# A change to a kernel

A Trainium2 kernel in Tile for eight cores. Each change is traced through the code before it is run; then its result is given, and at the end why.

## The inputs

From the reference program:

~~~python
kernel_name = 'mk_decoder_postln_d1_seqx_r4_f4fd8a'
~~~

The reference program's inputs, by name, type and shape, before any split over the cores:

~~~text
x: bfloat16 [4, 512, 512]
fside_BxS2xS2_0: bfloat16 [4, 512, 512]
ctx_1024: bfloat16 [4, 512, 256]
L0_attn_Wqkv: bfloat16 [512, 1536]
L0_attn_bqkv: bfloat16 [1536]
L0_attn_Wo: bfloat16 [512, 512]
L0_attn_bo: bfloat16 [512]
L0_ffn_gate_w: bfloat16 [16, 512]
L0_ffn_expert_bias: bfloat16 [16]
L0_ffn_w1: bfloat16 [16, 512, 352]
L0_ffn_w2: bfloat16 [16, 352, 512]
L0_ffn_w3: bfloat16 [16, 512, 352]
L0_ffn_sw1: bfloat16 [512, 704]
L0_ffn_sw2: bfloat16 [704, 512]
L0_ffn_sw3: bfloat16 [512, 704]
~~~

## The kernel

This version passes the check below.

~~~python
import numpy as np
import concourse.bass as bass
from concourse import mybir
from concourse.dve_ops import TENSOR_MUL_SAT
from concourse.masks import make_identity
BF = mybir.dt.bfloat16
F32 = mybir.dt.float32
F16 = mybir.dt.float16
OP = mybir.AluOpType
AF = mybir.ActivationFunctionType
AX = mybir.AxisListType
MAGIC = 1536.0
EPS_Q = 1e-6
FMAX = 3.4028234e38
GROUPS = [list(range(8))]
def input_shard_spec():
    b = ("core_a", "core_b")
    return {"x": (b, None, None), "fside_BxS2xS2_0": (b, None, None), "ctx_1024": (b, None, None)}
class K:
    def __init__(self, tc, ins, outs):
        self.tc, self.nc, self.ins, self.out = tc, tc.nc, ins, outs[0]
        self.n = 0
    def ps(self, shape, dt=F32, tag="ps", bufs=None):
        self.n += 1
        kw = {} if bufs is None else {"bufs": bufs}
        return self.psum.tile(shape, dt, tag=tag, name=f"ps{self.n}", **kw)
    def t(self, shape, dt, name, bufs=None, tag=None):
        self.n += 1
        kw = {} if bufs is None else {"bufs": bufs}
        return self.pool.tile(shape, dt, name=f"{name}_{self.n}", tag=tag or f"{name}_{self.n}", **kw)
    def copy(self, out, in_, eng):
        if eng == "v":
            self.nc.vector.tensor_copy(out, in_)
        else:
            self.nc.scalar.activation(out, in_, AF.Copy)
    def ag(self, o, i):
        tc = self.tc
        with tc.collective(replica_groups=GROUPS, shared_outs=[o], sems=1) as cc:
            (recv,) = cc.sems
            inc = cc.remote_dma_broadcast_einops(o, i, remote_sem=recv, repeat="R p f -> S p R f")
            cc.wait_inc(recv, 16, acquire=[o])
def kernel(tc, ins, outs):
    nc = tc.nc
    k = K(tc, ins, outs)
    V, S, G, T = nc.vector, nc.scalar, nc.gpsimd, nc.tensor
    out = outs[0]
    import ml_dtypes
    pp = np.arange(128)[:, None]
    ii = np.arange(128)[None, :]
    hm01 = np.zeros((2, 128, 2, 128), np.float32)
    hmneg = np.zeros((2, 128, 2, 128), np.float32)
    for h in range(2):
        own, oth = pp <= ii, pp <= ii + h - 1
        hm01[h] = np.stack([own, oth], 1)
        hmneg[h] = np.where(np.stack([own.T, oth.T], 1), 0.0, -30000.0)
    hm = np.stack([hm01, hmneg], 1).astype(ml_dtypes.bfloat16)
    mask_d = nc.inline_tensor(hm, name="cmask")
    cst_b = np.concatenate([np.broadcast_to(np.arange(256)[None], (128, 256)), (pp < ii)], 1)
    cstb_d = nc.inline_tensor(cst_b.astype(ml_dtypes.bfloat16), name="cstb")
    cst_f = np.concatenate([pp + 128 * np.arange(8)[None], np.broadcast_to(-2.4e-7 * np.arange(16)[None], (128, 16))], 1)
    cstf_d = nc.inline_tensor(cst_f.astype(np.float32), name="cstf")
    pid = nc.sync.partition_id()
    par = pid % 2
    order = tc.manual_schedule(engines={mybir.EngineType.PE, mybir.EngineType.SP})
    with order, tc.sbuf_pool(name="sb", bufs=1) as pool:
        k.pool = pool
        psA = tc.psum_pool(name="psA", bufs=2)
        k.psum = psA.__enter__()
        ps2 = lambda shape, dt=F32: k.ps(shape, dt, "s2", 3)
        t, ps = k.t, k.ps
        xk = t([128, 4, 512], BF, "xk", tag="xk")
        xv = ins["x"].rearrange("b (t p two) d -> (b two) p t d", two=2, p=128)
        nc.sync.dma_start(out=xk[:, 0:2, :], in_=xv[bass.ds(par, 1)].rearrange("o p t d -> p (o t) d"))
        nc.sync.dma_start(out=xk[:, 2:4, :], in_=xv[bass.ds(1 - par, 1)].rearrange("o p t d -> p (o t) d"))
        xo = xk[:, 0:2, :]
        wqkv = t([128, 4, 1536], BF, "wqkv", tag="T16")
        wq_v = ins["L0_attn_Wqkv"][:].rearrange("(c p) n -> p c n", p=128)
        for c in range(3):
            nc.sync.dma_start(out=wqkv[:, :, 512 * c : 512 * c + 512], in_=wq_v[:, :, 512 * c : 512 * c + 512])
        b12 = t([12, 128], BF, "b12")
        nc.scalar.dma_start(out=b12[:], in_=ins["L0_attn_bqkv"][:].rearrange("(c p) -> c p", p=128))
        bv = t([1, 512], BF, "bv")
        nc.scalar.dma_start(out=bv[:], in_=ins["L0_attn_bqkv"][1024:1536].rearrange("(o n) -> o n", o=1))
        bo = t([1, 512], BF, "bo")
        nc.scalar.dma_start(out=bo[:], in_=ins["L0_attn_bo"][:].rearrange("(o n) -> o n", o=1))
        mask = t([128, 2, 2, 128], BF, "mask")
        nc.sync.dma_start(out=mask[:], in_=mask_d[bass.ds(par, 1)].rearrange("o m p a n -> p (o m) a n"))
        wo = t([128, 4, 512], BF, "wo", tag="T4d")
        nc.sync.dma_start(out=wo[:], in_=ins["L0_attn_Wo"][:].rearrange("(c p) n -> p c n", p=128))
        w1q = t([128, 4, 512], BF, "w1q", tag="w1q")
        nc.sync.dma_start(out=w1q[:], in_=ins["fside_BxS2xS2_0"][0].rearrange("(c p) n -> p c n", p=128))
        w2q = t([128, 4, 256], BF, "w2q")
        nc.sync.dma_start(out=w2q[:], in_=ins["ctx_1024"][0].rearrange("(c p) n -> p c n", p=128))
        pair0 = nc.vector.partition_id() // 2 * 2
        gw = t([16, 512], BF, "gw")
        nc.scalar.dma_start(out=gw[:], in_=ins["L0_ffn_gate_w"][:])
        cstb = t([128, 384], BF, "cstb")
        nc.scalar.dma_start(out=cstb[:], in_=cstb_d[:])
        cstf = t([128, 24], F32, "cstf")
        nc.scalar.dma_start(out=cstf[:], in_=cstf_d[:])
        iota, triu, slotid = cstb[:, 0:256], cstb[:, 256:384], cstf[:, 0:8]
        eb = t([1, 16], BF, "eb")
        nc.scalar.dma_start(out=eb[:], in_=ins["L0_ffn_expert_bias"][:].rearrange("(o n) -> o n", o=1))
        SW1 = t([128, 4, 704], BF, "SW1")
        SW3 = t([128, 4, 704], BF, "SW3")
        SW2 = t([128, 6, 512], BF, "SW2")
        nc.sync.dma_start(out=SW1[:], in_=ins["L0_ffn_sw1"][:].rearrange("(c p) n -> p c n", p=128))
        nc.sync.dma_start(out=SW3[:], in_=ins["L0_ffn_sw3"][:].rearrange("(c p) n -> p c n", p=128))
        nc.sync.dma_start(out=SW2[:, 0:5, :], in_=ins["L0_ffn_sw2"][0:640, :].rearrange("(c p) n -> p c n", p=128))
        nc.sync.dma_start(out=SW2[0:64, 5, :], in_=ins["L0_ffn_sw2"][640:704, :])
        W1, W3 = {}, {}
        W2 = t([128, 8, 3, 512], BF, "W2", tag="W2")
        G.memset(W2[0:32, :, 2, :], 0.0)
        def load_w13(e, gate=None):
            W1[e] = t([128, 4, 352], BF, "W1", bufs=12, tag="W1")
            W3[e] = t([128, 4, 352], BF, "W3", bufs=12, tag="W3")
            if gate is not None:
                V.tensor_copy(W1[e][0:1, 0, 0:1], gate)
            nc.sync.dma_start(out=W1[e][:], in_=ins["L0_ffn_w1"][e].rearrange("(c p) i -> p c i", p=128))
            nc.sync.dma_start(out=W3[e][:], in_=ins["L0_ffn_w3"][e].rearrange("(c p) i -> p c i", p=128))
        def load_w2(e):
            nc.sync.dma_start(out=W2[:, e % 8, 0:2, :], in_=ins["L0_ffn_w2"][e][0:256, :].rearrange("(c p) d -> p c d", p=128))
            nc.sync.dma_start(out=W2[32:128, e % 8, 2, :], in_=ins["L0_ffn_w2"][e][256:352, :])
        def load_group(g, gate=None):
            for e in range(4 * g, 4 * g + 4):
                load_w13(e, gate if e == 4 * g else None)
                if g < 2:
                    load_w2(e)
        load_group(0)
        idb = t([128, 128], BF, "idb")
        make_identity(nc, idb[:])
        idf = t([128, 128], F32, "idf")
        make_identity(nc, idf[:])
        idh = t([128, 128], F16, "idh")
        make_identity(nc, idh[:])
        onesr = t([1, 128], BF, "onesr")
        V.memset(onesr[:], 1.0)
        onesf = t([128, 128], F32, "onesf")
        V.memset(onesf[:], 1.0)
        onesb = t([128, 128], BF, "onesb")
        G.memset(onesb[:], 1.0)
        zer = t([128, 128], BF, "zer")
        G.memset(zer[:], 0.0)
        epsln = t([128, 1], F32, "epsln")
        V.memset(epsln[:], 1e-5)
        dmy = t([1, 8], F32, "dmy")
        def act_table(i, func, after):
            S.activation(dmy[0:1, i : i + 1], after, func, scale=0.0)
        magic = t([128, 1], F32, "magic")
        V.memset(magic[:], MAGIC)
        wmx = t([128, 768], BF, "wmx", tag="xqT")
        wab = t([128, 4, 512], BF, "wab", tag="x1")
        U16 = mybir.dt.uint16
        for w_, n, lo in ((w1q, 512, 0), (w2q, 256, 512)):
            V.tensor_scalar(wab[:, :, 0:n].bitcast(U16), w_[:].bitcast(U16), 0x7FFF, None, OP.bitwise_and)
            V.tensor_tensor(wab[:, 0:2, 0:n], wab[:, 0:2, 0:n], wab[:, 2:4, 0:n], OP.max)
            V.tensor_tensor(wmx[:, lo : lo + n], wab[:, 0, 0:n], wab[:, 1, 0:n], OP.max)
        wz = t([128, 512], BF, "wz", tag="wr")
        V.memset(wz[:], 0.0)
        def warm(n, rhs=None, lhsT=None, bank=None):
            if n == 0:
                return
            rhs = wz[:] if rhs is None else rhs
            p_ = k.ps([128, 512], F32, "wm", 1) if bank is None else bank
            for _ in range(n):
                T.matmul(p_[:, 0 : rhs.free_size()], lhsT=idb[:] if lhsT is None else lhsT, rhs=rhs, start=True, stop=True)
        warm(9, lhsT=wz[:, 0:128], bank=ps([128, 512]))
        bT = t([128, 12], F32, "bT")
        p_ = ps([128, 12], BF)
        T.transpose(p_[:], b12[:], idb[0:12, 0:12])
        V.tensor_copy(bT[:], p_[:])
        xT = t([128, 4, 512], BF, "xT", tag="T4b")
        for jj in range(2):
            for c2 in range(2):
                p_ = ps([128, 2, 2, 128], BF)
                for ci in range(2):
                    for j in range(2):
                        c = 2 * c2 + ci
                        T.transpose(p_[:, ci, j, :], xk[:, 2 * jj + j, 128 * c : 128 * c + 128], idb[:])
                k.copy(xT[:, 2 * c2 : 2 * c2 + 2, 256 * jj : 256 * jj + 256], p_[:].rearrange("p c j n -> p c (j n)"), "v" if c2 else "s")
        qT = t([128, 4, 256], BF, "qT", tag="hq0")
        kT = t([128, 4, 512], BF, "kT", tag="T4c")
        va = t([128, 4, 16, 33], BF, "va", tag="T7")
        V.memset(va[:, :, :, 32:33], 1.0)
        sc_q = 1.0 / float(np.sqrt(32.0))
        def qk_proj(c):
            p_ = ps([128, 256])
            for d in range(4):
                T.matmul(p_[:], lhsT=wqkv[:, d, 128 * c : 128 * c + 128], rhs=xT[:, d, 0:256], start=d == 0, stop=d == 3)
            V.tensor_scalar(qT[:, c, :], p_[:], bT[:, c : c + 1], sc_q, OP.add, OP.mult)
            p_ = ps([128, 512])
            for d in range(4):
                T.matmul(p_[:], lhsT=wqkv[:, d, 512 + 128 * c : 512 + 128 * c + 128], rhs=xT[:, d, :], start=d == 0, stop=d == 3)
            if c % 2:
                V.tensor_scalar(kT[:, c, :], p_[:], bT[:, 4 + c : 5 + c], None, OP.add)
            else:
                S.activation(kT[:, c, :], p_[:], AF.Identity, bias=bT[:, 4 + c : 5 + c])
        def v_proj(j):
            p_ = ps([128, 512])
            for d in range(4):
                T.matmul(p_[:], lhsT=xT[:, d, 128 * j : 128 * j + 128], rhs=wqkv[:, d, 1024:1536], start=d == 0, stop=False)
            T.matmul(p_[:], lhsT=onesr[:], rhs=bv[:], start=False, stop=True)
            V.tensor_copy(va[:, j, :, 0:32], p_[:].rearrange("p (h n) -> p h n", h=16))
        ao = t([128, 2, 16, 32], BF, "ao", tag="ao")
        rl = t([128, 2, 16], F32, "rl")
        m01 = mask[:, 0]
        pts = {}
        def scores(c, cc):
            for rp in range(2):
                s_ = ps2([128, 2, 512])
                for ri in range(2):
                    r = 32 * (2 * rp + ri)
                    for a in range(2):
                        T.matmul(s_[:, ri, 256 * a : 256 * a + 256], lhsT=kT[r : r + 32, c, 256 * a : 256 * a + 128], rhs=qT[r : r + 32, c, :], start=True, stop=True)
                pt = t([128, 2, 2, 2, 128], BF, "pt1", bufs=3 if c == 2 else 4, tag="y" if c == 2 else "pt1")
                S.activation(pt[:].rearrange("p r a b n -> p r (a b n)"), s_[:], AF.Exp)
                V.tensor_tensor(pt[:, :, :, 0, :], pt[:, :, :, 0, :], m01.unsqueeze(1).to_broadcast([128, 2, 2, 128]), OP.mult)
                pts[(c, rp)] = pt
        def late(cp):
            for rp in range(2):
                s_ = ps2([128, 2, 2, 2, 128])
                for ri in range(2):
                    r = 32 * (2 * rp + ri)
                    for ci in range(2):
                        for a in range(2):
                            c = 2 * cp + ci
                            T.matmul(s_[:, ri, ci, a, :], lhsT=kT[r : r + 32, c, 256 * a + 128 : 256 * a + 256], rhs=qT[r : r + 32, c, 128:256], start=True, stop=True)
                pt = t([128, 2, 2, 2, 128], BF, "pt2", bufs=3, tag="pt2")
                S.activation(pt[:].rearrange("p r c a n -> p (r c a n)"), s_[:].rearrange("p r c a n -> p (r c a n)"), AF.Exp)
                v = pt[:].rearrange("p r c a n -> p (r c) a n")
                V.tensor_tensor(v, v, m01.unsqueeze(1).to_broadcast([128, 4, 2, 128]), OP.mult)
                pts[("l", cp, rp)] = pt
        def av(cp, fill=0):
            for tt in range(2):
                if fill:
                    warm(fill, bank=ps([128, 512]))
                o_ = ps([128, 8, 33])
                for hh in range(8):
                    ci, rr = hh // 4, hh % 4
                    h = 8 * cp + hh
                    p1, p2 = pts[(2 * cp + ci, rr // 2)], pts[("l", cp, rr // 2)]
                    blocks = [(p1[:, rr % 2, a, tt, :], va[:, 2 * a, h, :]) for a in range(2)]
                    if tt:
                        blocks += [(p2[:, rr % 2, ci, a, :], va[:, 2 * a + 1, h, :]) for a in range(2)]
                    for i, (l_, r_) in enumerate(blocks):
                        T.matmul(o_[:, hh, :], lhsT=l_, rhs=r_, start=i == 0, stop=i == len(blocks) - 1)
                rv_ = rl[:, tt, 8 * cp : 8 * cp + 8]
                V.reciprocal(rv_, o_[:, :, 32])
                V.tensor_tensor(ao[:, tt, 8 * cp : 8 * cp + 8, :], o_[:, :, 0:32], rv_.unsqueeze(2).to_broadcast([128, 8, 32]), OP.mult)
        qk_proj(0)
        qk_proj(1)
        scores(0, 0)
        scores(1, 0)
        v_proj(0)
        v_proj(2)
        late(0)
        v_proj(1)
        v_proj(3)
        qk_proj(2)
        scores(2, 1)
        qk_proj(3)
        scores(3, 1)
        av(0)
        late(1)
        aoT = t([128, 4, 256], BF, "aoT", tag="aoT")
        def ao_flip(c2):
            p_ = ps([128, 2, 2, 128], BF)
            for ci in range(2):
                for j in range(2):
                    T.transpose(p_[:, ci, j, :], ao[:, j].rearrange("p h n -> p (h n)")[:, 128 * (2 * c2 + ci) : 128 * (2 * c2 + ci) + 128], idb[:])
            k.copy(aoT[:, 2 * c2 : 2 * c2 + 2, :], p_[:].rearrange("p c j n -> p c (j n)"), "v")
        ao_flip(0)
        av(1, 3)
        warm(3, bank=ps([128, 512]))
        def attention_true_max():
            for tt in range(2):
                nj = 2 * (tt + 1)
                for h in range(16):
                    c, r = h // 4, 32 * (h % 4)
                    s_ = ps([128, nj, 128])
                    n = 0
                    for jb in range(tt + 1):
                        for a in range(2):
                            T.matmul(s_[:, n, :], lhsT=qT[r : r + 32, c, 128 * tt : 128 * tt + 128], rhs=kT[r : r + 32, c, 256 * a + 128 * jb : 256 * a + 128 * jb + 128], start=True, stop=True)
                            n += 1
                    sm = t([128, 4, 128], F32, "sm", bufs=4, tag="pt1")
                    if tt:
                        V.tensor_copy(sm[:, 0:2, :], s_[:, 0:2, :])
                    V.tensor_tensor(sm[:, nj - 2 : nj, :], s_[:, nj - 2 : nj, :], mask[:, 1], OP.add)
                    nm = t([128, 1], F32, "nm", bufs=2, tag="nm")
                    V.tensor_reduce(nm[:], sm[:, 0:nj, :], AX.XY, OP.max, negate=True)
                    pe = t([128, 4, 128], BF, "pe", bufs=4, tag="pt1")
                    S.activation(pe[:, 0:nj, :], sm[:, 0:nj, :], AF.Exp, bias=nm[:])
                    pt_ = ps([128, 4, 128], BF)
                    for j in range(nj):
                        T.transpose(pt_[:, j, :], pe[:, j, :], idb[:])
                    pt = t([128, 4, 128], BF, "ptf", bufs=3, tag="pt2")
                    V.tensor_copy(pt[:, 0:nj, :], pt_[:, 0:nj, :])
                    o_ = ps([128, 33])
                    for j in range(nj):
                        T.matmul(o_[:], lhsT=pt[:, j, :], rhs=va[:, 2 * (j % 2) + j // 2, h, :], start=j == 0, stop=j == nj - 1)
                    rs = t([128, 1], F32, "rs", bufs=2, tag="rs")
                    V.reciprocal(rs[:], o_[:, 32:33])
                    V.tensor_scalar(ao[:, tt, h, :], o_[:, 0:32], rs[:], None, OP.mult)
        psA.__exit__(None, None, None)
        psB = tc.psum_pool(name="psB", bufs=7)
        k.psum = psB.__enter__()
        flag = t([1, 1], mybir.dt.int32, "flag")
        act_table(0, AF.Sqrt, pts[("l", 1, 1)][0:1, 0, 0, 0, 0:1])
        def layernorm(src, dst, tagn):
            for i in range(2):
                st = t([128, 6], F32, "lnst", bufs=2, tag="lnst")
                mv = t([128, 2], F32, "lnmv", bufs=2, tag="lnmv")
                sd = t([128, 1], F32, "lnsd", bufs=2, tag="lnsd")
                rstd = t([128, 1], F32, "lnr", bufs=2, tag="lnr")
                V.bn_stats(st[:], src[i])
                V.bn_aggr(mv[:], st[:])
                S.activation(sd[:], mv[:, 1:2], AF.Sqrt, bias=epsln[:])
                V.reciprocal(rstd[:], sd[:])
                if i == 0:
                    nmr = t([128, 1], F32, "lnm", bufs=2, tag="lnm")
                    V.scalar_tensor_tensor(nmr[:], mv[:, 0:1], -1.0, rstd[:], OP.mult, OP.mult)
                    S.activation(dst[i], src[i], AF.Identity, bias=nmr[:], scale=rstd[:])
                else:
                    V.tensor_scalar(dst[i], src[i], mv[:, 0:1], rstd[:], OP.subtract, OP.mult)
        def amax_tok(src, nch, dst, cols):
            for i in range(2):
                p_ = ps([128, nch, 128])
                for c in range(nch):
                    T.transpose(p_[:, c, :], src[i][:, 128 * c : 128 * c + 128], idf[:])
                V.tensor_reduce(cols[:, i, :], p_[:], AX.X, OP.max, apply_absolute_value=True)
            V.tensor_tensor(dst, cols[:, 0, :], cols[:, 1, :], OP.max)
        cols1 = t([128, 2, 4], F32, "cols1")
        x1 = t([128, 2, 512], F32, "x1", tag="x1")
        send1 = t([128, 4], F32, "send1")
        def post_attn(early=lambda: None):
            pp_ = [ps([128, 512]) for _ in range(2)]
            for tt in range(2):
                T.matmul(pp_[tt][:], lhsT=idb[:], rhs=xo[:, tt, :], start=True, stop=False)
                T.matmul(pp_[tt][:], lhsT=onesr[:], rhs=bo[:], start=False, stop=False)
            early()
            st = t([128, 2, 6], F32, "pst", bufs=2, tag="pst")
            mv = t([128, 2, 2], F32, "pmv", bufs=2, tag="pmv")
            sd = t([128, 2, 2], F32, "psd", bufs=2, tag="psd")
            nmr = t([128, 1], F32, "lnm", bufs=2, tag="lnm")
            for tt in range(2):
                for c in range(4):
                    T.matmul(pp_[tt][:], lhsT=aoT[:, c, 128 * tt : 128 * tt + 128], rhs=wo[:, c, :], start=False, stop=c == 3)
                V.bn_stats(st[:, tt, :], pp_[tt][:])
                V.bn_aggr(mv[:, tt, :], st[:, tt, :])
                S.activation(sd[:, tt, 0:1], mv[:, tt, 1:2], AF.Sqrt, bias=epsln[:])
                if tt == 0:
                    V.reciprocal(sd[:, 0, 1:2], sd[:, 0, 0:1])
                    V.scalar_tensor_tensor(nmr[:], mv[:, 0, 0:1], -1.0, sd[:, 0, 1:2], OP.mult, OP.mult)
                    S.activation(x1[:, 0, :], pp_[0][:], AF.Identity, bias=nmr[:], scale=sd[:, 0, 1:2])
            V.reciprocal(sd[:, 1, 1:2], sd[:, 1, 0:1])
            V.tensor_scalar(x1[:, 1, :], pp_[1][:], mv[:, 1, 0:1], sd[:, 1, 1:2], OP.subtract, OP.mult)
            amax_tok([x1[:, 0, :], x1[:, 1, :]], 4, send1[:], cols1)
        rwi = t([128, 6], F32, "rwi")
        def early():
            p_ = ps([128, 6, 128], BF)
            for c in range(6):
                T.transpose(p_[:, c, :], wmx[:, 128 * c : 128 * c + 128], idb[:])
            V.tensor_reduce(rwi[:], p_[:], AX.X, OP.max, apply_absolute_value=True)
            ok = t([128, 32], F32, "ok")
            okc = t([128, 1], F32, "okc")
            rlf = rl[:].rearrange("p a h -> p (a h)")
            V.tensor_scalar(ok[:], rlf, 1e20, None, OP.is_lt)
            V.scalar_tensor_tensor(ok[:], rlf, 1e-30, ok[:], OP.is_gt, OP.mult)
            V.tensor_reduce(okc[:], ok[:], AX.X, OP.add)
            okc_.append(okc)
        okc_ = []
        with tc.manual_schedule(engines={mybir.EngineType.DVE, mybir.EngineType.Activation}):
            ao_flip(1)
            post_attn(early)
        rw1, rw2 = rwi[:, 0:4], rwi[:, 4:6]
        okp = ps([1, 1])
        T.matmul(okp[:], lhsT=okc_[0][:], rhs=onesf[:, 0:1], start=True, stop=True)
        V.tensor_scalar(flag[:], okp[:], 4095.5, None, OP.is_lt)
        V.tensor_scalar(rwi[:], rwi[:], EPS_Q, None, OP.max)
        V.reciprocal(rwi[:], rwi[:])
        bad = nc.values_load(flag[0:1, 0:1], engines=[mybir.EngineType.PE, mybir.EngineType.DVE, mybir.EngineType.Activation, mybir.EngineType.Pool, mybir.EngineType.SP], min_val=0, max_val=1)
        with tc.If(bad > 0, preferred_fallthrough_block=False):
            attention_true_max()
            ao_flip(0)
            ao_flip(1)
            post_attn()
        def bcast_row(col, n, eng, tagn="dg"):
            p_ = ps([128, n, 128])
            dg = t([128, 4, 128], F32, tagn, bufs=1, tag=tagn)
            for c in range(0, n, 2):
                if eng is V:
                    V.tensor_tensor(dg[:, c : c + 2, :], idf[:].unsqueeze(1).to_broadcast([128, 2, 128]), col[:, c : c + 2].unsqueeze(2).to_broadcast([128, 2, 128]), OP.mult)
                else:
                    for i in range(c, c + 2):
                        S.activation(dg[:, i, :], idf[:], AF.Copy, scale=col[:, i : i + 1])
                T.matmul(p_[:, c : c + 2, :], lhsT=onesf[:], rhs=dg[:, c : c + 2, :], start=True, stop=True)
            return p_[:].rearrange("p a b -> p (a b)")
        def smooth_quant(xs_in, wq, rw, nd, tagn, send, gate_group, post=None):
            nch = nd // 128
            allm = t([128, 8, nch], F32, f"allm{tagn}")
            k.ag(allm[:], send[:])
            ax = t([128, nch], F32, f"ax{tagn}")
            V.tensor_tensor(ax[:], allm[:, bass.ds(pair0, 1), :].rearrange("p o c -> p (o c)"), allm[:, bass.ds(pair0 + 1, 1), :].rearrange("p o c -> p (o c)"), OP.max)
            raw = t([128, nch], F32, f"raw{tagn}")
            V.scalar_tensor_tensor(raw[:], ax[:], EPS_Q, rw, OP.max, OP.mult)
            sv = t([128, nch], F32, f"sv{tagn}")
            S.activation(sv[:], raw[:], AF.Sqrt)
            V.tensor_scalar(sv[:], sv[:], EPS_Q, None, OP.max)
            rv = t([128, nch], F32, f"rv{tagn}")
            V.reciprocal(rv[:], sv[:])
            s_row = bcast_row(sv, nch, V)
            r_row = bcast_row(rv, nch, S, "dg2")
            load_group(gate_group, allm[0:1, 0, 0:1])
            scales = t([128, 6], F32, f"scl{tagn}")
            xqT = t([128, nch, 2, 128], BF, f"xqT{tagn}", tag="xqT")
            wqT = t([128, nch, 4, 128], BF, f"wqT{tagn}", tag="xk")
            def quant(src, row, idx, dstT, i, feng, nwarm):
                y = t([128, nd], F32, "y", bufs=3, tag="y")
                V.tensor_tensor(y[:], src, row, OP.mult)
                mx = t([128, 1], F32, f"mx{tagn}", bufs=3, tag=f"mx{tagn}")
                V.tensor_reduce(mx[:], y[:], AX.X, OP.max, apply_absolute_value=True)
                V.tensor_scalar(scales[:, idx : idx + 1], mx[:], EPS_Q, 1.0 / 127.0, OP.max, OP.mult)
                inv = t([128, 1], F32, f"inv{tagn}", bufs=3, tag=f"inv{tagn}")
                V.reciprocal(inv[:], scales[:, idx : idx + 1])
                q = t([128, nd], F16, "q", bufs=3, tag="q")
                S.activation(q[:], y[:], AF.Identity, bias=magic[:], scale=inv[:])
                p_ = ps([128, nch, 128], F16)
                for c in range(nch):
                    T.transpose(p_[:, c, :], q[:, 128 * c : 128 * c + 128], idh[:])
                if feng is S:
                    S.activation(dstT[:, :, i, :], p_[:], AF.Copy, bias=-MAGIC)
                else:
                    feng.tensor_scalar(dstT[:, :, i, :], p_[:], -MAGIC, None, OP.add)
                warm(nwarm, q[:], idh[:])
                return q
            for i in range(4):
                quant(wq[:, i, :], s_row, 2 + i, wqT, i, S, 2)
            quant(xs_in[0], r_row, 0, xqT, 0, S, 2)
            q = quant(xs_in[1], r_row, 1, xqT, 1, S, 0)
            if tagn == "1":
                act_table(1, AF.Silu, q[0:1, 0:1])
            wrow = bcast_row(scales[:, 2:6], 4, V)
            wr = t([128, 512], F32, "wr", tag="wr")
            S.activation(wr[:], wrow, AF.Copy)
            hs = []
            if post is not None:
                post(None, None)
            for i in range(2):
                p_ = ps([128, 512])
                for c in range(nch):
                    T.matmul(p_[:], lhsT=xqT[:, c, i, :], rhs=wqT[:, c].rearrange("p a b -> p (a b)"), start=c == 0, stop=c == nch - 1)
                h_ = t([128, 512], F32, f"hq{i}", tag=f"hq{i}")
                V.scalar_tensor_tensor(h_[:], p_[:], scales[:, i : i + 1], wr[:], OP.mult, OP.mult)
                hs.append(h_)
                if post is not None:
                    post(i, h_)
            return hs
        h1 = smooth_quant([x1[:, 0, :], x1[:, 1, :]], w1q, rw1, 512, "1", send1, 1)
        a = t([128, 2, 256], F32, "a", tag="aoT")
        for i in range(2):
            sg = t([128, 256], F32, "sg", bufs=2, tag="sg")
            S.activation(sg[:], h1[i][:, 0:256], AF.Silu)
            V.tensor_tensor(a[:, i, :], sg[:], h1[i][:, 256:512], OP.mult)
        act_table(2, AF.Sqrt, sg[0:1, 0:1])
        send2 = t([128, 2], F32, "send2")
        cols2 = t([128, 2, 2], F32, "cols2")
        amax_tok([a[:, 0, :], a[:, 1, :]], 2, send2[:], cols2)
        gwT = t([128, 4, 16], BF, "gwT")
        p_ = ps([128, 4, 16], BF)
        for c in range(4):
            T.transpose(p_[:, c, :], gw[:, 128 * c : 128 * c + 128], idb[0:16, 0:16])
        V.tensor_copy(gwT[:], p_[:])
        ebr = t([128, 16], F32, "ebr")
        p_ = ps([128, 16])
        T.matmul(p_[:], lhsT=onesr[:], rhs=eb[:], start=True, stop=True)
        V.tensor_tensor(ebr[:], p_[:], cstf[:, 8:24], OP.add)
        x2p = t([128, 2, 512], F32, "x2p", tag="T4b")
        x2 = t([128, 2, 512], F32, "x2", tag="T4d")
        x2T = t([128, 4, 256], BF, "x2T", tag="w1q")
        x2L = t([128, 4, 256], BF, "x2L", tag="T4c")
        gm = t([128, 2, 8], F32, "gm")
        V.memset(gm[:], -1e30)
        offB = t([128, 17], F32, "offB")
        V.memset(offB[:, 16:17], 1e9)
        order2 = tc.manual_schedule(engines={mybir.EngineType.DVE, mybir.EngineType.Activation})
        ln2 = {}
        def flip(src, dst, j, eng):
            p_ = ps([128, 4, 128], BF)
            for c in range(4):
                T.transpose(p_[:, c, :], src[:, j, 128 * c : 128 * c + 128], idb[:])
            k.copy(dst[:, :, 128 * j : 128 * j + 128], p_[:], eng)
        def post2(i, h_):
            if i is None:
                order2.__enter__()
                return
            if i == 1:
                ln2["xh"] = xh = t([128, 2, 512], BF, "xh", tag="hq0")
                mv, sd, rstd = ln2[0]
                V.reciprocal(rstd[:], sd[:])
                nmr = t([128, 1], F32, "lnm", bufs=2, tag="lnm")
                V.scalar_tensor_tensor(nmr[:], mv[:, 0:1], -1.0, rstd[:], OP.mult, OP.mult)
                S.activation(x2[:, 0, :], x2p[:, 0, :], AF.Identity, bias=nmr[:], scale=rstd[:])
                S.activation(xh[:, 0, :], x2[:, 0, :], AF.Copy)
            st = t([128, 6], F32, "lnst", bufs=2, tag="lnst")
            mv = t([128, 2], F32, "lnmv", bufs=2, tag="lnmv")
            sd = t([128, 1], F32, "lnsd", bufs=2, tag="lnsd")
            rstd = t([128, 1], F32, "lnr", bufs=2, tag="lnr")
            V.tensor_tensor(x2p[:, i, :], h_[:], x1[:, i, :], OP.add)
            V.bn_stats(st[:], x2p[:, i, :])
            V.bn_aggr(mv[:], st[:])
            S.activation(sd[:], mv[:, 1:2], AF.Sqrt, bias=epsln[:])
            ln2[i] = (mv, sd, rstd)
            if i == 1:
                ln2["xl"] = xl = t([128, 2, 512], BF, "xl", tag="hq1")
                V.tensor_tensor(xl[:, 0, :], x2[:, 0, :], xh[:, 0, :], OP.subtract)
                V.reciprocal(rstd[:], sd[:])
                V.tensor_scalar(x2[:, 1, :], x2p[:, 1, :], mv[:, 0:1], rstd[:], OP.subtract, OP.mult)
                S.activation(xh[:, 1, :], x2[:, 1, :], AF.Copy)
                act_table(3, AF.Sigmoid, xh[0:1, 1, 0:1])
        smooth_quant([a[:, 0, :], a[:, 1, :]], w2q, rw2, 256, "2", send2, 2, post2)
        xh, xl = ln2["xh"], ln2["xl"]
        flip(xh, x2T, 0, "v")
        flip(xl, x2L, 0, "v")
        V.tensor_tensor(xl[:, 1, :], x2[:, 1, :], xh[:, 1, :], OP.subtract)
        flip(xh, x2T, 1, "v")
        flip(xl, x2L, 1, "v")
        lg = ps([128, 2, 16])
        for j in range(2):
            for n, src in enumerate((x2T, x2L)):
                for c in range(4):
                    T.matmul(lg[:, j, :], lhsT=src[:, c, 128 * j : 128 * j + 128], rhs=gwT[:, c, :], start=n == 0 and c == 0, stop=n == 1 and c == 3)
        sc = t([128, 2, 16], F32, "sc")
        S.activation(sc[:], lg[:], AF.Sigmoid)
        act_table(4, AF.Silu, sc[0:1, 0, 0:1])
        scb = t([128, 2, 16], F32, "scb")
        V.tensor_tensor(scb[:], sc[:], ebr[:].unsqueeze(1).to_broadcast([128, 2, 16]), OP.add)
        V.tensor_reduce(gm[:, :, 0:4], scb[:].rearrange("p t (g e) -> p t g e", g=4), AX.X, OP.max)
        top = t([128, 2, 8], F32, "top")
        gsel = t([128, 2, 4], F32, "gsel")
        msk = t([128, 2, 16], F32, "msk")
        top4 = t([128, 2, 8], F32, "top4")
        for j in range(2):
            V.max(top[:, j, :], gm[:, j, :])
            V.tensor_scalar(gsel[:, j, :], gm[:, j, 0:4], top[:, j, 1:2], 1.0, OP.is_ge, OP.subtract)
        V.scalar_tensor_tensor(
            msk[:].rearrange("p t (g e) -> p (t g) e", g=4),
            gsel[:].rearrange("p t g -> p (t g)").unsqueeze(2).to_broadcast([128, 8, 4]),
            1e30,
            scb[:].rearrange("p t (g e) -> p (t g) e", g=4),
            OP.mult,
            OP.add,
        )
        selb = t([128, 2, 32], BF, "selb")
        nsel = t([128, 2, 16], F32, "nsel")
        for j in range(2):
            V.max(top4[:, j, :], msk[:, j, :])
            V.tensor_scalar(selb[:, j, 0:16], msk[:, j, :], top4[:, j, 3:4], None, OP.is_ge)
        ci = t([128, 2, 16], F32, "ci")
        for j in range(2):
            V.tensor_tensor_scan(ci[:, j, :], onesf[:, 0:16], selb[:, j, 0:16], 0.0, OP.mult, OP.add)
        V.tensor_tensor(selb[:, :, 16:32], ci[:], selb[:, :, 0:16], OP.subtract)
        V.tensor_scalar(nsel[:], selb[:, :, 0:16], -1000.0, 1000.0, OP.mult, OP.add)
        U = [ps([128, 2, 256]) for _ in range(3)] + [k.ps([128, 2, 256], F32, "wm", 1)]
        Y = [ps([128, 2, 256]) for _ in range(2)]
        flat = lambda b: b[:].rearrange("p a b -> p (a b)")
        nu = [0]
        def next_u():
            nu[0] += 1
            return U[(nu[0] - 1) % 4]
        def up_shared(c):
            n = 128 if c < 5 else 64
            u = next_u()
            for m, w in ((0, SW1), (1, SW3)):
                for d in range(4):
                    T.matmul(u[0:n, m, :], lhsT=w[:, d, 128 * c : 128 * c + n], rhs=x2T[:, d, :], start=d == 0, stop=d == 3)
            h_ = t([128, 256], BF, "hc", bufs=3, tag="pt2")
            sg = t([128, 256], BF, "sgc", bufs=3, tag="q")
            S.activation(sg[0:n], u[0:n, 0, :], AF.Silu)
            return h_[0:n], u[0:n, 1, :], sg[0:n], c
        def mul_shared(h_, u, sg, c):
            V.tensor_tensor(h_, u, sg, OP.mult)
        def down_shared(h_, u, sg, c):
            n = 128 if c < 5 else 64
            for j in range(2):
                T.matmul(flat(Y[j]), lhsT=h_[:, 128 * j : 128 * j + 128], rhs=SW2[0:n, c, :], start=c == 0, stop=c == 5)
        sh = [up_shared(0), up_shared(1)]
        mul_shared(*sh[0])
        cp = ps([128, 64])
        T.matmul(cp[:, 0:16], lhsT=triu, rhs=selb[:, 0, 0:16], start=True, stop=True)
        T.matmul(cp[:, 16:32], lhsT=onesb[:], rhs=selb[:, 0, 0:16], start=True, stop=False)
        T.matmul(cp[:, 16:32], lhsT=triu, rhs=selb[:, 1, 0:16], start=False, stop=True)
        for j in range(2):
            T.matmul(cp[:, 32:64], lhsT=onesb[:], rhs=selb[:, j, :], start=j == 0, stop=j == 1)
        I32 = mybir.dt.int32
        offi = t([1, 16], I32, "offi")
        cnti = t([1, 16], I32, "cnti")
        rk = t([128, 2, 16], F32, "rk")
        V.tensor_scalar(offi[:], cp[0:1, 48:64], 1024.0, None, OP.min)
        V.tensor_tensor(rk[:], cp[:, 0:32].rearrange("p (j e) -> p j e", j=2), nsel[:], OP.add)
        ET = mybir.EngineType
        why = "clamped when it is computed"
        _, offs = nc.values_load_multi_w_load_instructions(offi[0:1, 1:16], engines=[ET.DVE, ET.Activation, ET.Pool], min_val=0, max_val=1024, skip_runtime_bounds_check_because=why)
        win = lambda e: slice(0, 256) if e == 0 else bass.ds(offs[e - 1], 256)
        V.tensor_scalar(cnti[:], cp[0:1, 32:48], 1.0, 256.0, OP.max, OP.min)
        V.tensor_copy(offB[:, 0:16], cp[:, 48:64])
        P = [t([128, 1280], BF, "P0", tag="T4c"), t([128, 1280], BF, "P1", tag="xk")]
        todo = list(range(16))
        def build_P(n):
            for _ in range(min(n, len(todo))):
                e = todo.pop(0)
                for j in range(2):
                    V.tensor_scalar(P[j][:, win(e)], iota, rk[:, j, e : e + 1], None, OP.is_equal)
        build_P(2)
        mul_shared(*sh[1])
        for c in range(2, 6):
            down_shared(*sh[c - 2])
            sh.append(up_shared(c))
            build_P(4)
            mul_shared(*sh[c])
        _, cnts = nc.values_load_multi_w_load_instructions(cnti[0:1, :], engines=[ET.PE, ET.DVE], min_val=1, max_val=256, skip_runtime_bounds_check_because=why)
        sr = [T.shape_register(e) for e in range(16)]
        sv = [V.shape_register(e) for e in range(16)]
        for e in range(0, 16, 4):
            T.move_shape(sr[e : e + 4], [[(1, cnts[e + i])] for i in range(4)])
        for c in (4, 5):
            down_shared(*sh[c])
        zb = t([128, 2, 512], BF, "zb", tag="aoT")
        for j in range(2):
            S.activation(zb[:, j, :], flat(Y[j]), AF.Copy)
        xg = t([128, 4, 1280], BF, "xg", tag="T16")
        G.memset(xg[:, :, 1024:1280], 0.0)
        xge = {0: xg[:, :, 0:256]}
        yT = [t([128, 2, 1280], BF, "yTa", tag="T4b"), t([128, 2, 1280], BF, "yTb", tag="T4d")]
        wslot = t([128, 8], F32, "wslot")
        PT = t([128, 8, 256], BF, "PT", tag="x1")
        def gather(half, d):
            u = next_u()
            for j in range(2):
                T.matmul(flat(u), lhsT=xh[:, j, 128 * d : 128 * d + 128], rhs=P[j][:, 512 * half : 512 * half + 512], start=j == 0, stop=j == 1)
            k.copy(xg[:, d, 512 * half : 512 * half + 512], flat(u), "v" if d % 2 else "s")
        def slot_weights():
            sel = t([128, 2, 16], F32, "sel")
            V.tensor_tensor(sel[:], selb[:, :, 0:16], sc[:], OP.mult)
            wsum = t([128, 2], F32, "wsum")
            V.tensor_reduce(wsum[:], sel[:], AX.X, OP.add)
            V.reciprocal(wsum[:], wsum[:])
            cwb = t([128, 2, 16], BF, "cwb")
            V.tensor_tensor(cwb[:], sel[:], wsum[:].unsqueeze(2).to_broadcast([128, 2, 16]), OP.mult)
            wp = ps([128, 8, 16])
            for s in range(8):
                for j in range(2):
                    T.matmul(wp[:, s, :], lhsT=P[j][:, 128 * s : 128 * s + 128], rhs=cwb[:, j, :], start=j == 0, stop=j == 1)
            ge = t([128, 8, 17], F32, "ge")
            V.tensor_tensor(ge[:], slotid.unsqueeze(2).to_broadcast([128, 8, 17]), offB[:].unsqueeze(1).to_broadcast([128, 8, 17]), OP.is_ge)
            V.tensor_tensor(ge[:, :, 0:16], ge[:, :, 0:16], ge[:, :, 1:17], OP.subtract)
            V.tensor_tensor(ge[:, :, 0:16], ge[:, :, 0:16], wp[:], OP.mult)
            V.tensor_reduce(wslot[:], ge[:, :, 0:16], AX.X, OP.add)
        def flip_P(s0):
            p_ = ps([128, 4, 256], BF)
            for s in range(4):
                for j in range(2):
                    T.transpose(p_[:, s, 128 * j : 128 * j + 128], P[j][:, 128 * (s0 + s) : 128 * (s0 + s) + 128], idb[:])
            k.copy(PT[:, s0 : s0 + 4, :], p_[:], "v")
        def fetch(e):
            if 0 < e < 16:
                x_ = t([128, 4, 256], BF, "xge", bufs=3, tag="y")
                (V if e < 3 else G).tensor_copy(x_[:], xg[:, :, win(e)])
                xge[e] = x_[:]
        def up(e, c, h_):
            u = next_u()
            lo = (0, 128, 224)[c]
            for m, w in ((0, W1[e]), (1, W3[e])):
                for d in range(4):
                    T.matmul(u[:, m, :].shape_from_register(sr[e]), lhsT=w[:, d, lo : lo + 128], rhs=xge[e][:, d, :].shape_from_register(sr[e]), start=d == 0, stop=d == 3)
            sg = t([128, 256], BF, "sgc", bufs=3, tag="q")
            S.activation(sg[:], u[:, 0, :], AF.Silu)
            V.custom_op(TENSOR_MUL_SAT, out=h_[:, c, :].shape_from_register(sv[e]), in0=u[:, 1, :].shape_from_register(sv[e]), in1=sg[:].shape_from_register(sv[e]), s0=FMAX, s1=-FMAX)
        def down(e, c, h_):
            for d in range(4):
                T.matmul(Y[2 * (e % 2) + d // 2][:, d % 2, :].shape_from_register(sr[e]), lhsT=W2[:, e % 8, c, 128 * d : 128 * d + 128], rhs=h_[:, c, :].shape_from_register(sr[e]), start=c == 0 and d % 2 == 0, stop=c == 2 and d % 2 == 1)
            if c < 2:
                return
            for i in range(2):
                k.copy(yT[i][:, :, win(e)], Y[2 * (e % 2) + i][:], "v" if i or e % 4 == 3 else "s")
            if e < 8:
                load_w2(e + 8)
            if e < 4:
                load_w13(e + 12)
        pend = []
        def step(e, c, h_):
            up(e, c, h_)
            pend.append((e, c, h_))
            if len(pend) > 3:
                down(*pend.pop(0))
        he = lambda: t([128, 3, 256], BF, "he", bufs=3, tag="pt2")
        for d in range(4):
            gather(0, d)
        for e in range(0, 16, 4):
            V.move_shape(sv[e : e + 4], [[(1, cnts[e + i])] for i in range(4)])
        h_ = he()
        step(0, 0, h_)
        gather(1, 0)
        gather(1, 1)
        step(0, 1, h_)
        gather(1, 2)
        gather(1, 3)
        step(0, 2, h_)
        fetch(1)
        flip_P(0)
        fetch(2)
        flip_P(4)
        slot_weights()
        Y += [ps([128, 2, 256]) for _ in range(2)]
        for b in (2, 3):
            T.matmul(flat(Y[b]), lhsT=zer[:], rhs=xh[:, 0, :], start=True, stop=True)
        fetch(3)
        for e in range(1, 16):
            h_ = he()
            for c in range(3):
                step(e, c, h_)
            fetch(e + 3)
        yps = [flat(U[0]), flat(U[1])]
        for j in range(2):
            for n, src in enumerate((xh, xl, zb)):
                T.matmul(yps[j], lhsT=idb[:], rhs=src[:, j, :], start=n == 0, stop=False)
        while pend:
            down(*pend.pop(0))
        warm(4, xh[:, 0, :], idb[:], flat(U[2]))
        U[2:] = []
        Y.clear()
        def combine(s, yb):
            for j in range(2):
                T.matmul(yps[j], lhsT=PT[:, s, 128 * j : 128 * j + 128], rhs=yb, start=False, stop=s == 7)
        for s in range(8):
            p_ = ps([128, 4, 128], BF)
            for d in range(4):
                T.transpose(p_[:, d, :], yT[d // 2][:, d % 2, 128 * s : 128 * s + 128], idb[:])
            if s % 2 == 0:
                yb = t([128, 2, 512], BF, "yb", bufs=4, tag="pt1")
            dst, src = yb[:, s % 2, :], p_[:].rearrange("p c n -> p (c n)")
            if s in (1, 3, 5):
                S.activation(dst, src, AF.Copy, scale=wslot[:, s : s + 1])
            else:
                V.tensor_scalar(dst, src, wslot[:, s : s + 1], None, OP.mult)
            if s == 5:
                act_table(5, AF.Sqrt, dst[0:1, 0:1])
            pend.append((s, dst))
            if len(pend) > 2:
                combine(*pend.pop(0))
        while pend:
            combine(*pend.pop(0))
        xf = t([128, 2, 512], BF, "xf", tag="ao")
        layernorm(yps, [xf[:, 0, :], xf[:, 1, :]], "3")
        order2.__exit__(None, None, None)
        ya = t([128, 8, 1024], BF, "ya", tag="W2")
        k.ag(ya[:], xf[:].rearrange("p t d -> p (t d)"))
        ov = out.rearrange("b (t p two) d -> b two p t d", two=2, p=128)
        for r in range(8):
            [nc.sync, nc.scalar][r % 2].dma_start(out=ov[r // 2][r % 2], in_=ya[:, r, :].rearrange("p (t d) -> p t d", t=2))
        psB.__exit__(None, None, None)
~~~

## The check

Each version is built for the chip and then run in the instruction-level simulator with its race detector on. The run must end, and the outputs must be finite and agree with the reference within bounds. A version can fail by a data race, a semaphore race, a deadlock, NaN or inf, wrong values, a read of memory that it has not written, or a refusal by the build. The simulator fills memory that was never written with NaN and refuses most reads of bytes that still belong to an earlier tile. Tile gives a tile its slot at its first write; tiles of one tag take their slots in the order in which the code first writes them, while other ready work may be reordered; a deadlock over slots is found when the kernel is built. The race detector takes semaphore waits and drains, with what follows from them, as order. Queue order serves between TensorE's matmuls and transposes, except in the row-tile case below; on another engine it does not order a compute instruction's write after an earlier compute instruction's read, whatever the distance. It also counts as data races, when nothing orders them, two engines on one PSUM bank and 32-partition quadrant, reads included; two matmuls from different row tiles of one tiling mode into one bank and quadrant; and two Pool instructions in which different Q7 cores both read or both write the same 16 partitions, the cores being counted from each operand's start partition. A wait on an engine's compute instruction covers its earlier compute instructions. Most reads of SBUF or PSUM bytes last written under another tensor's name are refused, padding included.

## Change 1, to the kernel above

~~~diff
--- before.py
+++ after.py
@@ -148,13 +148,6 @@
             S.activation(dmy[0:1, i : i + 1], after, func, scale=0.0)
         magic = t([128, 1], F32, "magic")
         V.memset(magic[:], MAGIC)
-        wmx = t([128, 768], BF, "wmx", tag="xqT")
-        wab = t([128, 4, 512], BF, "wab", tag="x1")
-        U16 = mybir.dt.uint16
-        for w_, n, lo in ((w1q, 512, 0), (w2q, 256, 512)):
-            V.tensor_scalar(wab[:, :, 0:n].bitcast(U16), w_[:].bitcast(U16), 0x7FFF, None, OP.bitwise_and)
-            V.tensor_tensor(wab[:, 0:2, 0:n], wab[:, 0:2, 0:n], wab[:, 2:4, 0:n], OP.max)
-            V.tensor_tensor(wmx[:, lo : lo + n], wab[:, 0, 0:n], wab[:, 1, 0:n], OP.max)
         wz = t([128, 512], BF, "wz", tag="wr")
         V.memset(wz[:], 0.0)
         def warm(n, rhs=None, lhsT=None, bank=None):
@@ -254,6 +247,13 @@
         v_proj(0)
         v_proj(2)
         late(0)
+        wmx = t([128, 768], BF, "wmx", tag="xqT")
+        wab = t([128, 4, 512], BF, "wab", tag="x1")
+        U16 = mybir.dt.uint16
+        for w_, n, lo in ((w1q, 512, 0), (w2q, 256, 512)):
+            V.tensor_scalar(wab[:, :, 0:n].bitcast(U16), w_[:].bitcast(U16), 0x7FFF, None, OP.bitwise_and)
+            V.tensor_tensor(wab[:, 0:2, 0:n], wab[:, 0:2, 0:n], wab[:, 2:4, 0:n], OP.max)
+            V.tensor_tensor(wmx[:, lo : lo + n], wab[:, 0, 0:n], wab[:, 1, 0:n], OP.max)
         v_proj(1)
         v_proj(3)
         qk_proj(2)
@@ -333,17 +333,15 @@
         cols1 = t([128, 2, 4], F32, "cols1")
         x1 = t([128, 2, 512], F32, "x1", tag="x1")
         send1 = t([128, 4], F32, "send1")
-        def post_attn(early=lambda: None):
+        def post_attn(mid=lambda: None):
             pp_ = [ps([128, 512]) for _ in range(2)]
-            for tt in range(2):
-                T.matmul(pp_[tt][:], lhsT=idb[:], rhs=xo[:, tt, :], start=True, stop=False)
-                T.matmul(pp_[tt][:], lhsT=onesr[:], rhs=bo[:], start=False, stop=False)
-            early()
             st = t([128, 2, 6], F32, "pst", bufs=2, tag="pst")
             mv = t([128, 2, 2], F32, "pmv", bufs=2, tag="pmv")
             sd = t([128, 2, 2], F32, "psd", bufs=2, tag="psd")
             nmr = t([128, 1], F32, "lnm", bufs=2, tag="lnm")
             for tt in range(2):
+                T.matmul(pp_[tt][:], lhsT=idb[:], rhs=xo[:, tt, :], start=True, stop=False)
+                T.matmul(pp_[tt][:], lhsT=onesr[:], rhs=bo[:], start=False, stop=False)
                 for c in range(4):
                     T.matmul(pp_[tt][:], lhsT=aoT[:, c, 128 * tt : 128 * tt + 128], rhs=wo[:, c, :], start=False, stop=c == 3)
                 V.bn_stats(st[:, tt, :], pp_[tt][:])
@@ -353,15 +351,17 @@
                     V.reciprocal(sd[:, 0, 1:2], sd[:, 0, 0:1])
                     V.scalar_tensor_tensor(nmr[:], mv[:, 0, 0:1], -1.0, sd[:, 0, 1:2], OP.mult, OP.mult)
                     S.activation(x1[:, 0, :], pp_[0][:], AF.Identity, bias=nmr[:], scale=sd[:, 0, 1:2])
+                    mid()
             V.reciprocal(sd[:, 1, 1:2], sd[:, 1, 0:1])
             V.tensor_scalar(x1[:, 1, :], pp_[1][:], mv[:, 1, 0:1], sd[:, 1, 1:2], OP.subtract, OP.mult)
             amax_tok([x1[:, 0, :], x1[:, 1, :]], 4, send1[:], cols1)
         rwi = t([128, 6], F32, "rwi")
+        def w_max(lo, hi):
+            p_ = ps([128, hi - lo, 128], BF)
+            for c in range(lo, hi):
+                T.transpose(p_[:, c - lo, :], wmx[:, 128 * c : 128 * c + 128], idb[:])
+            V.tensor_reduce(rwi[:, lo:hi], p_[:], AX.X, OP.max, apply_absolute_value=True)
         def early():
-            p_ = ps([128, 6, 128], BF)
-            for c in range(6):
-                T.transpose(p_[:, c, :], wmx[:, 128 * c : 128 * c + 128], idb[:])
-            V.tensor_reduce(rwi[:], p_[:], AX.X, OP.max, apply_absolute_value=True)
             ok = t([128, 32], F32, "ok")
             okc = t([128, 1], F32, "okc")
             rlf = rl[:].rearrange("p a h -> p (a h)")
@@ -372,13 +372,16 @@
         okc_ = []
         with tc.manual_schedule(engines={mybir.EngineType.DVE, mybir.EngineType.Activation}):
             ao_flip(1)
-            post_attn(early)
+            early()
+            post_attn(lambda: w_max(0, 4))
         rw1, rw2 = rwi[:, 0:4], rwi[:, 4:6]
         okp = ps([1, 1])
         T.matmul(okp[:], lhsT=okc_[0][:], rhs=onesf[:, 0:1], start=True, stop=True)
         V.tensor_scalar(flag[:], okp[:], 4095.5, None, OP.is_lt)
-        V.tensor_scalar(rwi[:], rwi[:], EPS_Q, None, OP.max)
-        V.reciprocal(rwi[:], rwi[:])
+        def w_inv(lo, hi):
+            V.tensor_scalar(rwi[:, lo:hi], rwi[:, lo:hi], EPS_Q, None, OP.max)
+            V.reciprocal(rwi[:, lo:hi], rwi[:, lo:hi])
+        w_inv(0, 4)
         bad = nc.values_load(flag[0:1, 0:1], engines=[mybir.EngineType.PE, mybir.EngineType.DVE, mybir.EngineType.Activation, mybir.EngineType.Pool, mybir.EngineType.SP], min_val=0, max_val=1)
         with tc.If(bad > 0, preferred_fallthrough_block=False):
             attention_true_max()
@@ -466,6 +469,8 @@
         send2 = t([128, 2], F32, "send2")
         cols2 = t([128, 2, 2], F32, "cols2")
         amax_tok([a[:, 0, :], a[:, 1, :]], 2, send2[:], cols2)
+        w_max(4, 6)
+        w_inv(4, 6)
         gwT = t([128, 4, 16], BF, "gwT")
         p_ = ps([128, 4, 16], BF)
         for c in range(4):
~~~

### Trace

1. The diff, hunk by hunk.
 - Hunk 1 removes the `wmx`/`wab` block (tags `xqT` and `x1`) from before `wz`.
 - Hunk 2 puts the same block after `late(0)`, with the same tags, shapes and inputs `w1q`, `w2q`.
 - Hunk 3 renames `early` to `mid` in `post_attn` and moves the two opening matmuls of each bank `pp_[tt]` into the `tt` loop.
 - Hunk 4 calls `mid()` after the tt=0 write of `x1[:, 0, :]`. It adds `w_max(lo, hi)`, which transposes `wmx` chunks into a `ps` bank and reduces into `rwi[:, lo:hi]`, and it removes the six-chunk form from `early`.
 - Hunk 5 calls `early()` before `post_attn(lambda: w_max(0, 4))` and splits the clamp and reciprocal into `w_inv(0, 4)`.
 - Hunk 6 calls `w_max(4, 6)` and `w_inv(4, 6)` after the first `smooth_quant` and the second `amax_tok`.

2. Hunks 1 and 2: who uses `wmx` and `wab` between the old and new positions? The lines between include `warm`, the `xT` transposes, `qk_proj`, `scores`, `v_proj` and `late`. None of the lines between names `wmx`, `wab` or `U16`. `w1q` and `w2q` are filled by their `nc.sync.dma_start` calls earlier. `wab` is the first tile of tag `x1`; the next is `x1` itself, created after the block and first written in `post_attn`. All accessors of `wab` are the vector lines of the block, so its release needs nothing later. The loop runs twice: n=512, lo=0 fills wmx columns 0..511; n=256, lo=512 fills 512..767. All 768 columns are written, and `w_max` reads 128*c for c = 0..5. This part closes.

3. Hunk 3: does the new matmul order break an accumulation group? For tt=0 the order is identity matmul with `start=True`, bias row, four `aoT` matmuls, the last with `stop=True`; then the same for tt=1 in its own bank. The two `pp_` tiles are separate `ps` tiles and by the Tile page each is padded to a bank, so one `start` cannot clear the other's bits. Each group is contiguous in its bank. Closed by `pp_ = [ps([128, 512]) for _ in range(2)]`.

4. Hunk 4, first call: `mid()` runs `w_max(0, 4)` with tt=0. The tile is `[128, 4, 128]` BF, 1024 bytes per partition, inside one 2 KiB bank. The transposes' output is BF like their input, c - lo runs 0..3, and each output run is 128 elements, even and aligned. The reduce writes `rwi[:, 0:4]`. There are 7 slots of tag `ps`: at that moment the `ao_flip(1)` tile, two `pp_` and this one are in use at most. Inside the manual order on DVE and Activation, this reduce sits after the tt=0 reciprocal and before `bn_stats` of tt=1. Its producers on PE come before tt=1's matmuls in code order, so PE and DVE agree. No cycle here. Inside the `If`, `post_attn()` uses the empty default, and `rwi` is untouched.

5. Hunk 5: does `early()` before `post_attn` read something unwritten? It reads `rl`, which both `av(0)` and `av(1, 3)` wrote for all 32 columns. `okc_` is appended before `okc_[0]` is read. `w_inv(0, 4)` touches columns 0..3, which `w_max(0, 4)` wrote. `rw1` in the first `smooth_quant` is columns 0:4. Columns 4:6 are first written by `w_max(4, 6)`, and their reader, `rw2`, belongs to the second `smooth_quant`, later in the code. No unwritten read.

6. Hunk 6: is `wmx` still alive when `w_max(4, 6)` reads columns 512..767? Its tag is `xqT`, through `self.pool.tile(... tag=tag ...)` with no `bufs`, in `tc.sbuf_pool(name="sb", bufs=1)`. So tag `xqT` has one slot. The next tile of that tag is in the first `smooth_quant`: `xqT = t([128, nch, 2, 128], BF, f"xqT{tagn}", tag="xqT")`. Its first write is `S.activation(dstT[:, :, i, :], p_[:], AF.Copy, bias=-MAGIC)` in `quant(xs_in[0], r_row, 0, xqT, 0, S, 2)`.

7. What does that first write wait for? The one slot is free only when `wmx` is released, and a release depends on all accessors of the tile. Those accessors now include the two transposes `T.transpose(p_[:, c - lo, :], wmx[:, 128 * c : 128 * c + 128], idb[:])` for c = 4 and 5, which the code places after the whole first `smooth_quant` and after `amax_tok(..., send2[:], cols2)`. Before the change all six transposes were inside `early`, ahead of `smooth_quant`.

8. Can the scheduler lift those two transposes ahead? Their data are ready long before. But the engine is TensorE, and `order = tc.manual_schedule(engines={mybir.EngineType.PE, mybir.EngineType.SP})` encloses the whole kernel body by `with order, ...`. So PE keeps code order. Before the transposes on PE come `T.matmul(p_[:], lhsT=xqT[:, c, i, :], rhs=..., ...)` for i = 0, 1 and c = 0..3, which read `xqT1`, and also the transposes of `amax_tok`, which read `a`, computed from `h1`.

9. The cycle, with counts: slot 1 of 1 of tag `xqT` holds `wmx`. `xqT1`'s first write waits for `wmx`'s release. The release waits for PE transposes c = 4, 5. They wait in PE order behind the eight matmuls on `xqT1`. Those wait for `xqT1`'s writes. Nothing breaks the cycle: no second buffer, no other tag. The `If` block does not help either, since it touches no tile of this tag.

10. Could it appear instead as a stale read? That would need `xqT1` to take the slot while `wmx` still has a reader. Tile holds the slot until all accessors are done, so the scheduler finds no instruction that can proceed, and a deadlock over slots is found at build.

11. Other resources of hunk 6: the `ps` tile `[128, 2, 128]` BF is 512 bytes, and its reduce writes `rwi[:, 4:6]`. `w_inv(4, 6)` follows it and precedes `raw` of the second call. `order2` is entered only later, in `post2`, so DVE is free there. These are sound but are never reached.

12. Weighing: the moved block, the reordered groups and the split `rwi` hold up. The single-slot tag `xqT` shared by `wmx` and `xqT1`, with the last reads of `wmx` behind PE's readers of `xqT1`, makes a cycle on every schedule and is met first, at the build. The forecast is a deadlock.

Verdict before the run: it deadlocks (chance of passing: 3 in 100).

### Result

The version deadlocked.

~~~text
concourse.bass_interp.DeadlockException: Deadlock detected!
Tile xqT1_399_1519 (needed by I-1607, InstActivation from kernel.py::435) is waiting for a slot of tag 'xqT' of pool 'sb' (bufs=1); all of that tag's slots are held by wmx_68_337.
If the tiles on a line above must be live at the same time, raise bufs= for their tag or give some of them another tag.
Core 0, ins I-1636, InstMatmult from kernel.py::455 deadlocked waiting for instruction I-1607, InstActivation from kernel.py::435 to complete in instruction I-1636
Core 0, ins I-1637, InstMatmult from kernel.py::455 deadlocked waiting for instruction I-1607, InstActivation from kernel.py::435 to complete in instruction I-1637
Core 0, ins I-1637, InstMatmult from kernel.py::455 deadlocked waiting for instruction I-1636, InstMatmult from kernel.py::455 to start in instruction I-1637
Core 0, ins I-1638, InstMatmult from kernel.py::455 deadlocked waiting for instruction I-1637, InstMatmult from kernel.py::455 to start in instruction I-1638
Core 0, ins I-1641, InstTensorScalarPtr from kernel.py::457 deadlocked waiting for instruction I-1639, InstMatmult from kernel.py::455 to complete in instruction I-1641
Core 0, ins I-1643, InstMatmult from kernel.py::455 deadlocked waiting for instruction 
~~~

## Trying a fix

Steps 6 to 9 of the trace found this fault. `xqT1_399_1519` needs the one slot of tag `xqT`, which `wmx_68_337` holds; I-1636 to I-1638 are PE matmuls on `xqT1`, ahead of `w_max(4, 6)` in PE order. `wmx` needs memory outside that tag, so the late reads can stay.

~~~diff
--- before.py
+++ after.py
@@ -248,5 +248,5 @@
         v_proj(2)
         late(0)
-        wmx = t([128, 768], BF, "wmx", tag="xqT")
+        wmx = t([128, 768], BF, "wmx")
         wab = t([128, 4, 512], BF, "wab", tag="x1")
         U16 = mybir.dt.uint16
~~~

With a tag of its own, `wmx` may live past the first `smooth_quant`, and `xqT1` takes a free slot. Tag `xqT` keeps its 2048 bytes per partition, so the patch adds 1536. A count of the pool's tags gives about 209,000 bytes before it, against roughly 212,992 usable, so about 2,400 remain. The risks are a slip in that count and a fault hidden so far; the bank counts and the split `rwi` columns look sound. Chance of passing: 88 in 100.

The patched version passed the check.

The run confirms that a tag of its own for `wmx` removes the wait, and that the 1536 added bytes per partition fit; it does not confirm the total of about 209,000, and the patched version was not run on a chip. The patch cures the fault and keeps every move of the change, giving up only that space. Calling `w_max(4, 6)` before the first `smooth_quant` would also serve, but takes back its late placement. Memory outside the tag was not strictly needed: a second slot of tag `xqT` would break the wait too, for 2048 added bytes instead of 1536; that it fits was not run.

## Why change 1 failed

A tile's slot is free for the next tile of its tag only after all accessors of the first have run; that rule is Tile's own. With `bufs=1` and `tc.manual_schedule(engines={mybir.EngineType.PE, mybir.EngineType.SP})`, the last reads of the first tile must stand on PE ahead of the second tile's readers. Before the change all six transposes ran in `early`, ahead of `smooth_quant`, which kept that order.

On a chip. The build stops while the instructions are being ordered, so no program exists and nothing reaches a chip.

The trace in hindsight. The forecast was right, and by the true cause. Steps 6 to 9 decided it, and they hold.

Step 4's "this reduce sits after the tt=0 reciprocal and before `bn_stats` of tt=1" holds as well: on DVE only `V.scalar_tensor_tensor(nmr[:], ...)` stands between that reciprocal and the reduce. The eight matmuls of step 9 recount as 2 × 4. Step 10's doubt is settled: the build stopped on the slot, with no stale read. The lines of hunk 6, called sound in step 11 but never reached, stand unchanged in the patched version, which passed.

To carry over. When a change moves a tile's last read later, find the tile that needs its slot next (with one slot, the next tile of the tag). Check whether the moved read must wait, through data or through an engine held in code order, for that tile's first write or for anything that needs it; if so, and no other slot is free, that is a deadlock.
